# A change to a kernel

A Trainium2 kernel in raw Bass. Each change is traced through the code before it is run; then its result is given, and at the end why.

## The inputs

From the reference program:

~~~python
kernel_name = 'mk_xattn_ffn_d4_seqx_r8_a664a6'
~~~

The reference program's inputs, by name, type and shape:

~~~text
x: float32 [8, 128, 128]
ctx_1024: float32 [8, 128, 128]
mask_Bx1xSxS2_bk0: bool [8, 1, 128, 128]
L0_xattn_Wq: float32 [128, 128]
L0_xattn_Wk: float32 [128, 128]
L0_xattn_Wv: float32 [128, 128]
L0_xattn_Wo: float32 [128, 128]
L0_ffn_Ws: float32 [128, 8]
L0_ffn_bs: float32 [8]
L0_ffn_W1: float32 [8, 128, 512]
L0_ffn_b1: float32 [8, 512]
L0_ffn_W2: float32 [8, 512, 128]
L0_ffn_b2: float32 [8, 128]
L1_xattn_W_q: float32 [128, 128]
L1_xattn_W_k: float32 [128, 128]
L1_xattn_W_v: float32 [128, 128]
L1_xattn_W_proj: float32 [128, 128]
L1_xattn_b_proj: float32 [128]
L1_ffn_w_gate: float32 [384, 128]
L1_ffn_w_up: float32 [384, 128]
L1_ffn_w_down: float32 [128, 384]
L2_xattn_Wq: float32 [128, 128]
L2_xattn_bq: float32 [128]
L2_xattn_Wkv: float32 [128, 256]
L2_xattn_bkv: float32 [256]
L2_xattn_Wo: float32 [128, 128]
L2_xattn_bo: float32 [128]
L2_ffn_centroids: float32 [8, 128]
L2_ffn_ln_g: float32 [8, 128]
L2_ffn_ln_b: float32 [8, 128]
L2_ffn_W1: float32 [8, 128, 512]
L2_ffn_b1: float32 [8, 512]
L2_ffn_W2: float32 [8, 512, 128]
L2_ffn_b2: float32 [8, 128]
L3_xattn_Wq: float32 [16, 128, 8]
L3_xattn_bq: float32 [16, 8]
L3_xattn_Wk: float32 [16, 128, 8]
L3_xattn_bk: float32 [16, 8]
L3_xattn_Wv: float32 [16, 128, 8]
L3_xattn_bv: float32 [16, 8]
L3_xattn_Wo: float32 [128, 128]
L3_xattn_bo: float32 [128]
L3_ffn_routers: float32 [4, 128, 16]
L3_ffn_W1: float32 [16, 128, 512]
L3_ffn_W2: float32 [16, 512, 128]
~~~

## The kernel

This version passes the check below. Parts that the changes do not touch are left out, as marked.

~~~python
import concourse.bass as bass
from concourse import mybir
from contextlib import ExitStack
F32 = mybir.dt.float32
BF16 = mybir.dt.bfloat16
I32 = mybir.dt.int32
U32 = mybir.dt.uint32
U8 = mybir.dt.uint8
ALU = mybir.AluOpType
ACT = mybir.ActivationFunctionType
AX = mybir.AxisListType
P = 128
B = 8
D = 128
H, DH = 16, 8
# ... lines 16 to 20 left out
F = 512
FC = F // P
QF = 384
QC = QF // P
E8, E16 = 8, 16
# ... lines 26 to 33 left out
ORDER = [g for n in range(GS) for g in (n, GS + 2 * n, GS + 2 * n + 1)]
# ... lines 35 to 39 left out
FIRST = NG - 3
NT = 4
BITS = [26, 22, 18, 14, 10, 6, 2, 0]
# ... lines 43 to 66 left out
        self.before, self.par = before, par
# ... lines 68 to 80 left out
def build(nc, a, out):
    ctx = ExitStack()
    with ctx:
# ... lines 84 to 86 left out
        def S(name):
            if name not in sems:
                sems[name] = ctx.enter_context(nc.semaphore(name))
            return sems[name]
# ... lines 91 to 103 left out
        scr = sb("scr", [P, 3 * QC * B * P])
        PT = [scr[:, 0:2048].rearrange("p (c n) -> p c n", c=2), scr[:, 6144:8192].rearrange("p (c n) -> p c n", c=2)]
        QT = scr[:, 2048:4096].rearrange("p (c b q) -> p c b q", c=2, b=B)
        Km = scr[:, 4096:6144].rearrange("p (u c v k) -> p u c v k", u=KB, c=2, v=2)
        hot = scr[:, 4096:8192].bitcast(BF16).rearrange("p (e b s) -> p e b s", e=E8, b=B)
        probs = scr[:, 4096:5120].rearrange("p (b e k) -> p b e k", b=B, e=E8)
        prob1 = probs[:, :, :, 0]
        same = scr[:, 9152:9216].bitcast(BF16)
        above = scr[:, 8192:8704].bitcast(BF16)
        tv = scr[:, 8704:8704 + E8 * B * 5 // 2].bitcast(BF16).rearrange("p (e b n) -> p e b n", e=E8, b=B)
        prest = scr[:, 8896:8896 + B * E8].rearrange("p (e b) -> p e b", e=E8)
        ties = scr[:, 8960:8960 + 3 * B * E8].rearrange("p (n b e) -> p n b e", n=3, b=B)
        brow = scr[0:2 * 8, 4096:4096 + P].rearrange("p (h r) -> p h r", h=HC)
        craw = scr[:, 0:B * D].rearrange("p (b d) -> p b d", b=B)
# ... lines 118 to 129 left out
        ident = sb("ident", [P, P])
# ... lines 131 to 146 left out
        big = sb("big", [P, 4 * E8 * F])
        wraw = big[:, 2 * E8 * F:2 * E8 * F + 1280].rearrange("p (n d) -> p n d", n=10)
        wqr = big[:, 2 * E8 * F + 1280:2 * E8 * F + 2432].rearrange("p (n k) -> p n k", n=3)
        W1 = {0: big[:, 0:E8 * F], 2: big[:, 2 * E8 * F:3 * E8 * F], 3: big[:, 0:E16 * F]}
        W2 = {0: big[:, E8 * F:2 * E8 * F], 2: big[:, 3 * E8 * F:4 * E8 * F], 3: big[:, E16 * F:2 * E16 * F]}
        b1r = sb("b1r", [P, E8, F])
        b2r = sb("b2r", [P, E8, D])
        nb1 = sb("nb1", [P, FC + 1, E8])
        nbd = scr[:, 8320:8320 + GD * (FC + 1) * NS].rearrange("p (q c u) -> p q c u", q=GD, c=FC + 1)
        b28 = sb("b28", [E8, D])
        b2p = sb("b2p", [E8, D])
        lnT = sb("lnT", [P, 2, E8])
        b8 = sb("b8", [E8, F])
# ... lines 160 to 171 left out
        before = sb("before", [P, E16 + 1])
# ... lines 173 to 175 left out
        iot = scr[:, 8448:8448 + P].bitcast(I32)
# ... lines 177 to 184 left out
        jcmp = scr[0:1, 7040:7040 + NB * E16].rearrange("p (j e) -> p j e", j=NB)
# ... lines 186 to 198 left out
        hb = sb("hb", [P, F])
        oU = hb
        hs = sb("hs", [P, F])
        hT = sb("hT", [P, F])
# ... lines 203 to 210 left out
        idx = sb("idx", [P, E8], I32)
        idxf = sb("idxf", [P, E8])
        rv = sb("rv", [P, E8])
        xn2 = scr[:, 2048:3072].rearrange("p (b d) -> p b d", b=B)
# ... lines 215 to 221 stand in the diff
        KTf = KT[:, :, :, :].rearrange("p c b k -> p (c b k)")
        W1d = [KTf[:, 0:2 * F], KTf[:, 2 * F:4 * F], scr[:, 7296:7296 + 2 * F],
               b2r[:, :, :].rearrange("p e d -> p (e d)")]
        W1x = [KTf[:, 0:2 * F], KTf[:, 2 * F:4 * F], x[:, :, :].rearrange("p b d -> p (b d)"),
               b2r[:, :, :].rearrange("p e d -> p (e d)")]
        W2d = [b1r[:, 2 * n:2 * n + 2, :].rearrange("p u f -> p (u f)") for n in range(4)]
        xsg = scr[:, 0:1024].rearrange("p (a d) -> p a d", a=XG)
        ysg = scr[:, 1024:1024 + NG * D].rearrange("p (a d) -> p a d", a=NG)
        yt = scr[:, 3072:4096].rearrange("p (b d) -> p b d", b=B)
        lane1 = scr[:, 4096:4608].bitcast(BF16).rearrange("p (s b) -> p s b", b=B)
        hsg = scr[:, 4608:5632].rearrange("p (a f) -> p a f", a=2)
        hTg = scr[:, 5632:6656].rearrange("p (a f) -> p a f", a=2)
        group1 = scr[:, 6656:6656 + B * NG // 2].bitcast(BF16).rearrange("p (b g) -> p b g", b=B)
        tokg = scr[:, 6720:6720 + B * NG].bitcast(BF16).rearrange("p (b n g) -> p b n g", b=B, n=2)
        rows = scr[:, 0:NG * RW].rearrange("p (g c) -> p g c", g=NG)
        lanen = scr[:, 3120:3888].bitcast(BF16).rearrange("p (s b) -> p s b", b=NG)
        groupn = scr[:, 3888:3960].bitcast(BF16).rearrange("p (b g) -> p b g", b=NG)
        fromg = scr[:, 3960:4104].bitcast(BF16).rearrange("p (b n g) -> p b n g", b=NG, n=2)
        wg = scr[:, 4104:4320].bitcast(BF16).rearrange("p (b g n) -> p b g n", b=NG, n=3)
# ... lines 241 to 248 left out
        xr_d = nc.dram_tensor("xr_d", (B * P + P, RW), F32, kind="Internal").ap()
        y0_d = nc.dram_tensor("y0_d", (NG * P + P, RW), F32, kind="Internal").ap()
        y1_d = nc.dram_tensor("y1_d", (NG * P + P, RW), F32, kind="Internal").ap()
        rows_from = [xr_d, y0_d, y1_d, y0_d]
        rows_to = [y0_d, y1_d, y0_d]
# ... lines 254 to 259 stand in the diff
        am = sb("am", [P, 7])
        qs = sb("qs", [P, 4, 2])
        qo = sb("qo", [P, 3, 2])
        QG, QU, QV = (scr[:, QC * B * P * n:QC * B * P * (n + 1)].rearrange("p (c t) -> p c t", c=QC) for n in range(3))
        QGi, QUi, QVi = (t.bitcast(I32) for t in (QG, QU, QV))
        PAIRS = [slice(2 * c, 2 * c + 2) for c in range(QC)]
        GU = [(0, 0, 0), (1, 2, 0), (2, 4, 0), (0, 1, 1), (1, 3, 1), (2, 5, 1)]
        magic, unmagic = wrc[:, 0:1], wrc[:, 1:2]
        psum = ctx.enter_context(nc.psum_tensor("psum", [P, 8, 512], F32))
        bank = [psum[:, n, :] for n in range(8)]
# ... lines 270 to 316 left out
        def act_xT(act, L, k):
            t = XT_PARTS[k]
            act.wait_ge(S("xT_ps"), 5 * CHOICE[L] + k + 2)
            act.activation(xnT[:, P * t.start:P * t.stop], bank[XT_BANK[k]][:, 0:P * len(t)], ACT.Copy
                           ).then_inc(S("xT_copied"), 1)
        def act_attention(act, L):
            n0 = B * L
            def copies(dst, src_sem, done, row, which):
                for n in which:
                    h, c = n // 2, n % 2
                    act.wait_ge(S(src_sem), 4 * L + n + 1)
                    act.activation(dst[:, c, 4 * h:4 * h + 4, :].rearrange("p b k -> p (b k)"), bank[4 + n],
                                   ACT.Identity, bias=bcol[:, row, c:c + 1]).then_inc(S(done), 1)
            def exp(i, c):
# ... lines 331 to 333 left out
                act.activation(PT[i % 2][:, c, :], pair(WU), ACT.Exp, scale=SCALE
                               ).then_inc(S(f"exp{c}"), 1)
            def copy_oU(i):
# ... lines 337 to 339 left out
                act.activation(oU[:, :], bank[6], ACT.Copy).then_inc(S("oU_copied"), 1)
            def copy_oT(i):
                act.wait_ge(S("oT_ps"), n0 + i + 1)
                act.activation(oT[:, :], outs(i)[:, 0:P], ACT.Copy).then_inc(S("oT_copied"), 1)
            copies(KT, "k_ps", "k_copied", 4 + L, range(4))
            for n in range(2):
                act.wait_ge(S("xnT_ps"), 2 * XT[L] + n + 1)
                act.activation(xnT[:, 512 * n:512 * n + 512], bank[6 * n], ACT.Copy).then_inc(S("xnT_copied"), 1)
# ... lines 348 to 362 left out
        def tile_stats(dve, tiles, src):
            for b in tiles:
                last = dve.bn_stats(stats[:, b, :], src[:, b, :])
            return last
        def part_variance(dve, link, n, i, last):
            link(dve, last)
            for b in PARTS[n][i]:
                last = dve.bn_aggr(mv[:, b, :], stats[:, b, :])
            last.then_inc(S("var_ready"), 1)
        def normalise_tiles(dve, n, i, src, dst, tiles):
            dve.wait_ge(S("rstd_ready"), part(n, i))
            for b in tiles:
                dve.tensor_scalar(dst[:, b, :], src[:, b, :], mv[:, b, 0:1], rstd[:, b:b + 1],
                                  ALU.subtract, ALU.mult).then_inc(S("xn_ready"), 1)
        def sum_and_normalise(dve, link, n, add):
            for i, tiles in enumerate(HALVES):
                add(i)
                part_variance(dve, link, n, i, tile_stats(dve, tiles, x))
            for i, tiles in enumerate(HALVES):
                normalise_tiles(dve, n, i, x, xn, tiles)
        def dve_values(dve, L):
            if L > 0:
                dve.wait_ge(S("ld_bo"), 16 * 5)
            for n in range(2):
                dve.wait_ge(S("v_ps"), 2 * L + n + 1)
                src = bank[2 + n].rearrange("p (b h d) -> p b h d", b=4, h=H)
                dst = Va[:, 4 * n:4 * n + 4, :, 0:DH]
                if L in VB:
                    for b in range(4):
                        last = dve.tensor_tensor(dst[:, b], src[:, b],
                                                 bv[:, VB[L], :].rearrange("p (h d) -> p h d", h=H), ALU.add)
                else:
                    last = dve.tensor_copy(dst, src)
            last.then_inc(S("v_copied"), 1)
        def dve_attention(dve, link, L):
# ... lines 398 to 450 left out
            for i in range(B + 2):
# ... lines 452 to 464 left out
                if i >= B:
                    dve.wait_ge(S("x_res"), n0 + i - 2)
                    last = tile_stats(dve, [i - 3], x)
                if i == B:
                    part_variance(dve, link, n, 0, last)
# ... lines 470 to 482 left out
                if 2 < i < B:
                    dve.wait_ge(S("x_res"), n0 + i - 2)
                    last = tile_stats(dve, [i - 3], x)
# ... lines 486 to 502 left out
        def unread(pe, b, n):
            for _ in range(n):
                pe.matmul(bank[b], identb[:, :], spareb, start=True, stop=True)
        def unread_beside(pe, n):
            for _ in range(n):
                pe.matmul(bank[6][:, 256:512], identb[:, :], spareb[:, 0:256], start=False, stop=True, skip_group_check=True)
        def pe_xnT(pe, ready, n):
            for b in range(B):
                if b == ENDED[0].stop:
                    unread(pe, 5, 5)
                pe.wait_ge(S(ready), n + b + 1)
                ins = pe.transpose(bank[b // 4][:, P * (b % 4):P * (b % 4) + P], xn[:, b, :], ident[:, :])
                if b % 4 == 3:
                    ins.then_inc(S("xnT_ps"), 1)
        def pe_attention(pe, L):
            n0 = B * L
            if L == 1:
                pe.wait_ge(S("ld_wv"), 64)
                pe.wait_ge(S("fill_ready"), 2)
# ... lines 522 to 528 stand in the diff
            def project(w, src, n):
                h, c = n // 2, n % 2
                return pe.matmul(bank[4 + n], w[:, L, HC * c:HC * c + HC, :].rearrange("p h r -> p (h r)"),
                                 src[:, 512 * h:512 * h + 512], start=True, stop=True)
            def phase(p, n):
# ... lines 534 to 549 left out
                if scoring:
                    for s in (n, n + 2):
                        rows = slice(32 * s, 32 * s + 32)
                        ins = pe.matmul(bank[2 * c + s // 2][:, 2 * P * n:2 * P * n + 2 * P], QT[rows, c, i, :],
                                        Km[rows, i % KB, c, :, :].rearrange("p v k -> p (v k)"),
                                        start=n == 0, stop=L > 1, skip_group_check=True)
                    if n == 1 and L != 1:
                        ins.then_inc(S(f"scores{c}"), 1)
                if weighing:
                    for v in range(2):
                        for s in (1 - n, 3 - n):
                            rows = slice(32 * s, 32 * s + 32)
                            k = P * (2 * (1 - n) + v)
                            ins = pe.matmul(bank[WU + s // 2][:, k:k + P], Km[rows, j % KB, d, v, :], Qa[rows, d, :],
                                            start=n == 0 and v == 0, stop=L > 0, skip_group_check=True)
# ... lines 565 to 569 left out
                if scoring and L == 1:
                    for r in range(2):
                        ins = pe.matmul(bank[2 * c + r].rearrange("p (j k) -> p j k", j=4), identb[:, :],
                                        fill[:, i, :].unsqueeze(1).to_broadcast([P, 4, P]),
                                        start=False, stop=True, skip_group_check=True)
                    ins.then_inc(S(f"scores{c}"), 1)
                if weighing and L == 0:
                    for r in range(2):
                        for v in range(HV):
                            k = P * (HV * r + v)
                            ins = pe.matmul(bank[WU + r][:, P * v:P * v + P], ind[:, j % 2, d, k:k + P], identb[:, :],
                                            start=False, stop=True, skip_group_check=True)
                    ins.then_inc(S(f"weights_ps{d}"), 1)
            def mask_zeros(i, c):
                pe.wait_ge(S(f"zeros{c}"), i + 1)
                for r in range(2):
                    ins = pe.matmul(bank[2 * c + r], identb[:, :], ind[:, i % 2, c, 512 * r:512 * r + 512],
                                    start=False, stop=True, skip_group_check=True)
                ins.then_inc(S(f"masked{c}"), 1)
            def turn_maxima(i):
# ... lines 590 to 593 left out
                for c in range(2):
                    ins = pe.transpose(bank[7][:, P * c:P * c + P], Mpf[:, P * c:P * c + P], ident[:, :])
# ... lines 596 to 609 left out
            def turn_outputs(i):
# ... lines 611 to 615 left out
                for g in range(4):
                    ins = pe.transpose(turned(i)[:, P * g:P * g + P], oU[:, P * g:P * g + P], ident[:, :])
                ins.then_inc(S("avs_ps"), 1)
            def out_transpose(i):
                pe.wait_ge(S("o_ready"), n0 + i + 1)
                pe.transpose(outs(i)[:, 0:P], o_sb[:, :], ident[:, :]).then_inc(S("oT_ps"), 1)
# ... lines 622 to 625 left out
            def turn(n):
                for b in HALVES[n]:
                    pe.wait_ge(S("xn_ready"), XR[L] + b + 1)
                    ins = pe.transpose(bank[6 * n][:, P * (b % 4):P * (b % 4) + P], xn[:, b, :], ident[:, :])
# ... lines 630 to 639 left out
                if b % 4 == 3:
                    ins.then_inc(S("v_ps"), 1)
            if L == 1:
                pe.wait_ge(S("x_combined"), 2)
# ... lines 644 to 650 stand in the diff
            pe.wait_ge(S("k_copied"), 4 * L + 3)
            turn(1)
            pe.wait_ge(S("q_copied"), 4 * L + 1)
            phase(0, 0)
# ... lines 655 to 669 left out
            for i in range(B):
# ... lines 671 to 674 left out
                if i == B - 1 and L == 1:
                    unread(pe, 0, 4)
# ... lines 677 to 683 left out
                if i == 0 and L > 0:
                    unread(pe, 6, 4)
# ... lines 686 to 694 left out
                if i == 0 and L > 0:
                    pe.wait_ge(S("qa_ready"), n0 + 2)
                    unread(pe, 7, 2)
                if i == B - 1 and L == 1:
                    unread(pe, 0, 2)
                if i > 0:
                    turn_outputs(i - 1)
            def turn_x(k):
                t = XT_PARTS[k]
                pe.wait_ge(S("x_res"), n0 + t.stop)
                for b in t:
                    ins = pe.transpose(bank[XT_BANK[k]][:, P * (b - t.start):P * (b - t.start) + P], x[:, b, :], ident[:, :])
# ... lines 707 to 729 left out
            else:
                unread(pe, 0, 2)
            turn_outputs(B - 1)
            out_project(B - 2)
            if L in CHOICE:
                turn_x(1)
                unread(pe, 6, 2)
            else:
                unread(pe, 0, 4)
# ... lines 739 to 741 left out
            else:
                unread(pe, 0, 2)
# ... lines 744 to 750 left out
            else:
                unread(pe, 0, 3)
        def steps(nb, first, last, step):
            for j in range(first, last):
# ... lines 755 to 757 left out
        def pe_blocks(pe, m, pick):
            n0 = m.before
            w1, w2 = W1[m.layer], W2[m.layer]
            def tokens(j, p):
# ... lines 762 to 764 left out
                pe.transpose(bank[0][:, 0:P], xs[:, p, :], ident[:, :]).then_inc(S("xsT_ps"), 1)
            def hidden(j, p):
                e = expert(pe, m, j)
                pe.wait_ge(S("xsT_copied"), n0 + j + 1)
                pe.matmul(bank[1], xsT[:, p, :], w1[:, bass.ds(e * F, F)], start=True, stop=True
# ... lines 770 to 806 left out
        def act_blocks(act, m):
            n0 = m.before
            def hidden(j, p):
# ... lines 810 to 812 left out
                act.activation(hs[:, :], hb[:, :], ACT.Gelu_apprx_tanh).then_inc(S("h_ready"), 1)
# ... lines 814 to 817 left out
        def dve_blocks(dve, link, m, hots, chosen):
            n0 = m.before
            def copy_hT(j):
# ... lines 821 to 823 left out
                dve.tensor_copy(hT[:, :], bank[2]).then_inc(S("hT_copied"), 1)
# ... lines 825 to 937 left out
        def dve_digits(dve, link):
# ... lines 939 to 943 left out
            for r in range(WHOLE):
                last = dve.tensor_scalar(kvm[:, r:r + 1], kv[:, r + 1:r + 2], -2.0 ** BITS[r], None, ALU.add)
# ... lines 946 to 1076 left out
        def act_later_weights(act):
            act.wait_ge(S("late_ps"), 1)
            for n, dst in enumerate((wq[:, 1, :, 0:DH], wk[:, 1, :, 0:DH])):
                act.activation(dst, bank[2][:, P * n:P * n + P].rearrange("p (h d) -> p h d", h=H), ACT.Copy)
            act.activation(wv[:, 1, :], bank[2][:, 2 * P:3 * P], ACT.Copy)
            act.activation(wo[:, 1, :], bank[2][:, 3 * P:4 * P], ACT.Copy).then_inc(S("late_copied"), 1)
            act.wait_ge(S("late_ps"), 2)
            act.activation(lnT[:, :, :].rearrange("p n e -> p (n e)"), bank[3][:, 0:2 * E8], ACT.Copy)
            act.activation(nb1[:, FC, :], bank[3][:, 0:E8], ACT.Copy)
            act.activation(rw[:, 1, :], bank[3][:, 2 * E8:3 * E8], ACT.Copy).then_inc(S("late_copied"), 1)
            for n in range(3):
                act.wait_ge(S("late_ps"), n + 3)
                act.activation(wqT[:, n, :], bank[[0, 1, 5][n]][:, 0:QF], ACT.Copy).then_inc(S("late_copied"), 1)
        def act_keep(act):
            act.wait_ge(S("late_ps"), 6)
            act.activation(keepT[:, :, :], psum[:, 2:4, :].rearrange("p a (b q) -> p (a b) q", b=4), ACT.Copy, scale=-1.0 / FILL, bias=1.0).then_inc(S("late_copied"), 1)
        def scale_of(k):
            return qs[:, k, :] if k < 3 else qo[:, k - 3, :]
        def dve_scale(dve, link, k, unit=None):
            if unit is not None:
                link(dve, dve.tensor_scalar(am[:, 4:5], unit, 1.0 / QMAX, None, ALU.mult))
            dst = scale_of(k)
            dve.wait_ge(S("max_all_ps"), k + 1)
            link(dve, dve.tensor_reduce(am[:, 5:6], bank[7][:, 0:P], AX.X, ALU.max))
            by = 1.0 / QMAX if unit is None else am[:, 4:5]
            link(dve, dve.tensor_scalar(dst[:, 0:1], am[:, 5:6], by, TINY, ALU.mult, ALU.max))
            ins = dve.reciprocal(dst[:, 1:2], dst[:, 0:1])
            if unit is not None:
                link(dve, ins)
                ins = dve.tensor_scalar(dst[:, 1:2], dst[:, 1:2], unit, None, ALU.mult)
            ins.then_inc(S("q_scale"), 1)
            dve.wait_ge(S("q_scale"), k + 1)
            return dst
        def pe_scale(pe, k):
            pe.wait_ge(S("row_max"), k + 1)
            pe.matmul(bank[7][:, 0:P], am[:, 6:7].to_broadcast([P, P]), ident[:, :], start=True, stop=True
                      ).then_inc(S("max_all_ps"), 1)
        def dve_quantised(dve, link):
# ... lines 1115 to 1124 left out
            dve.wait_ge(S("act_scaled"), 1)
            dve.tensor_scalar(h1, h1, MAGIC, None, ALU.subtract).then_inc(S("xnT_copied"), 1)
            def row_max_products(which):
                for n in range(6):
                    dve.wait_ge(S("gu_ps"), 6 * which + n + 1)
                    c, k, h = GU[n] if which == 0 else GU[n // 2 + 3 * (n % 2)]
                    last = dve.tensor_reduce(rs[:, n:n + 1], bank[k], AX.X, ALU.max, apply_absolute_value=True)
                link(dve, last)
# ... lines 1133 to 1137 left out
            def marked(c):
                dve.wait_ge(S("gate_taken"), 1)
                dve.wait_ge(S("sigmoid_whole"), c + 1)
                return dve.scalar_tensor_tensor(QV[:, c, :], QVi[:, c, :], 65535.0, QGi[:, c, :], ALU.min, ALU.mult)
            def largest(c):
                return dve.tensor_reduce(rs[:, c:c + 1], QV[:, c, :], AX.X, ALU.max, apply_absolute_value=True)
            def largest_of_all():
                dve.tensor_reduce(am[:, 6:7], rs[:, 0:QC], AX.X, ALU.max).then_inc(S("row_max"), 1)
# ... lines 1146 to 1149 left out
            for c in range(1, QC):
                link(dve, marked(c))
                last = largest(c)
            link(dve, last)
# ... lines 1154 to 1156 left out
            for c in range(QC):
                if c == 0:
                    link(dve, dve.tensor_scalar(QVi[:, c, :], QV[:, c, :], qv[:, 1:2], None, ALU.mult))
                else:
                    dve.wait_ge(S("act_scaled"), c + 1)
                dve.wait_ge(S("up_taken"), c + 1)
                link(dve, dve.tensor_tensor(QV[:, c, :], QVi[:, c, :], QUi[:, c, :], ALU.mult))
                last = largest(c)
            link(dve, last)
# ... lines 1166 to 1168 left out
            for v in (QV[:, 0, 0:512], QV[:, 0, 512:1024], QV[:, 1, :]):
# ... lines 1170 to 1177 left out
        def act_quantised(act):
            act.activation(spare[:, :], half[:, 0:1], ACT.Sigmoid)
            act.wait_ge(S("xnT_ps"), 6)
            act.wait_ge(S("q_scale"), 1)
            act.activation(xnT[:, 512:1024], bank[1], ACT.Identity, scale=scale_of(0)[:, 1:2], bias=magic
                           ).then_inc(S("act_scaled"), 1)
            act.wait_ge(S("gu_ps"), 6)
            act.wait_ge(S("q_scale"), 2)
            qg = scale_of(1)
            for c in range(1, QC):
                act.activation(QGi[:, c, :].rearrange("p (h n) -> p h n", h=2), psum[:, PAIRS[c], :], ACT.Copy,
                               scale=qg[:, 1:2]).then_inc(S("gate2_taken"), 1)
            for c in range(QC):
# ... lines 1191 to 1194 left out
                act.activation(QV[:, c, :], QGi[:, c, :], ACT.Sigmoid, scale=qg[:, 0:1]).then_inc(S("act_step"), 1)
                act.wait_ge(S("act_step"), c + 1)
                act.activation(QVi[:, c, :], QV[:, c, :], ACT.Copy, scale=65536.0).then_inc(S("sigmoid_whole"), 1)
            act.wait_ge(S("q_scale"), 3)
# ... lines 1199 to 1204 stand in the diff
            act.wait_ge(S("b1_folded_ps"), 2)
# ... lines 1206 to 1221 stand in the diff
            pool.wait_ge(S("b1z_clear"), 2)
            pool.tensor_copy(lnz[:, :, E8 - 1], lnT[:, 1, :]).then_inc(S("b1z_clear"), 1)
            pool.tensor_copy(lanesx[:, :, :], lanes[:, :].unsqueeze(2).to_broadcast([P, P, NG]))
        def pe_quantised(pe):
            def fold_b1_rows(experts):
                y = bank[6][0:E8, :]
                for e in experts:
                    if e == 0:
                        pe.matmul(y, ident[0:E8, 0:E8], b8[:, :], start=True, stop=False)
                        pe.wait_ge(S("b1z_clear"), 3)
                    ins = pe.matmul(y, lnz[:, e, E8 - 1 - e:2 * E8 - 1 - e], W1[2][:, F * e:F * e + F],
                                    start=False, stop=e == E8 - 1)
                    if e == E8 - 1:
                        ins.then_inc(S("b1_folded_ps"), 1)
            def turn_b1():
                pe.wait_ge(S("b1_copied"), 1)
                for c in range(FC):
# ... lines 1239 to 1255 stand in the diff
                          ).then_inc(S("gu_ps"), 1)
            pe.wait_ge(S("ld_e2"), 16 * (1 + FC))
            pe.wait_ge(S("ld_b2"), 32)
            pe.wait_ge(S("oU_copied"), 2 * B)
# ... lines 1260 to 1269 left out
            for c in range(QC):
# ... lines 1271 to 1275 left out
                product(1, c + 3)
            pe_scale(pe, 2)
            fold_b1_rows(range(E8 - 2))
            pe_scale(pe, 3)
# ... lines 1280 to 1290 stand in the diff
                elif c == 1:
                    pe.wait_ge(S("o_whole"), 3)
                else:
                    pe.wait_ge(S("act_scaled"), 4)
                for b in HALVES[n]:
                    ins = pe.matmul(bank[n][:, P * (b % 4):P * (b % 4) + P], QV[:, c, P * b:P * b + P],
                                    wqT[:, 2, P * c:P * c + P], start=c == 0 and b % 4 == 0, stop=c == QC - 1,
                                    skip_group_check=True)
                if c == QC - 1:
# ... lines 1300 to 1317 left out
        def staged_experts(engine, li, d):
            if d % 2 == 0:
                _, group_experts[engine] = nc.values_load_multi_w_load_instructions(
                    be[0:1, 2 * d:2 * d + NS], engines=[engine], min_val=0, max_val=LAY[li + 1].E - 1,
                    skip_runtime_bounds_check_because="a count of at most E experts, clamped to E - 1 when written")
            return group_experts[engine][2 * (d % 2):2 * (d % 2) + 2]
        def weights(w, ring, li, g, u):
            q = order(li)[g]
            if q < GS:
                return w[LAY[li + 1].layer][:, F * (NS * q + u):F * (NS * q + u) + F]
            return ring[(2 * (q - GS) + u // 2) % len(ring)][:, F * (u % 2):F * (u % 2) + F]
# ... lines 1329 to 1342 left out
        def act_stage(act, li, d):
# ... lines 1344 to 1348 left out
            for u, e in enumerate(staged_experts(mybir.EngineType.Activation, li, d)):
                ins = act.activation(W2d[d % len(W2d)][:, F * u:F * u + F], W2[k.layer][:, bass.ds(e * F, F)], ACT.Copy)
            ins.then_inc(S("w2_staged"), 1)
        def act_steps(act, li, hidden, outputs):
# ... lines 1353 to 1356 left out
            for t in range(nb + 2):
                if t < nb:
                    hidden(t)
                if t > 1 and outputs is not None:
# ... lines 1361 to 1364 left out
        def act_routed(act):
            def normalise_again(i):
                act.wait_ge(S("norm2_ready"), i + 1)
                for b in PARTS[XL[2] + 1][i]:
                    act.activation(xn2[:, b, :], x[:, b, :], ACT.Identity, scale=s2[:, b:b + 1], bias=m2[:, b:b + 1]
                                   ).then_inc(S("xn2_ready"), 1)
            normalise_again(0)
            for n in range(2):
# ... lines 1373 to 1381 stand in the diff
                act.wait_ge(S("h_ps"), n + 1)
# ... lines 1383 to 1388 stand in the diff
            act_steps(act, -1, hidden, outputs)
        def act_layer(act, li):
            k = LAY[li + 1]
            nt = OLD[li]
            if li == 0:
                act.wait_ge(S("norm2_ready"), len(ENDED) + 1)
                for b in range(EARLY, 6):
                    act.activation(xn[:, b, :], x[:, b, :], ACT.Identity, scale=rstd[:, b:b + 1], bias=m2[:, b:b + 1]
                                   ).then_inc(S("xn2_ready"), 1)
# ... lines 1398 to 1400 left out
            if li == 0:
                act.wait_ge(S("ld_e3"), 16 * (1 + FC))
# ... lines 1403 to 1408 left out
            def outputs(g):
# ... lines 1410 to 1412 left out
                act.activation(rows[:, g, 0:D], bank[[5, 7][g % 2]][:, 0:D], ACT.Copy,
                               scale=wslot[:, ORDER[g]:ORDER[g] + 1]).then_inc(S("y_ready"), 1)
            act_steps(act, li, hidden, outputs if li < NT - 1 else None)
        def pool_routed(pool):
# ... lines 1417 to 1435 left out
            def columns(q):
                for d in (2 * q, 2 * q + 1):
                    for u, e in enumerate(staged_experts(mybir.EngineType.Pool, -1, d)):
# ... lines 1439 to 1452 left out
        def pool_layer(pool, link, li):
# ... lines 1454 to 1480 left out
            last = li == NT - 1
            for g in range(NG):
# ... lines 1483 to 1487 left out
                if last and g == 8:
                    numbers(0)
                gather(g)
                if last and g >= 8:
                    scatter(g - 8)
            if last:
# ... lines 1494 to 1527 left out
        def dve_stage(dve, li, d):
# ... lines 1529 to 1535 left out
            for u, e in enumerate(staged_experts(mybir.EngineType.DVE, li, d)):
                ins = dve.tensor_copy((W1d if li < 0 else W1x)[d % len(W1d)][:, F * u:F * u + F], W1[k.layer][:, bass.ds(e * F, F)])
# ... lines 1538 to 1540 left out
        def dve_routed(dve, link):
# ... lines 1542 to 1569 left out
            def copy_xsT(g):
# ... lines 1571 to 1577 left out
                dve.tensor_tensor(blocks(xsT[:, g % 2, :]), blocks(bank[0][:, 0:P]),
                                  lane_columns(g)[:, FC, :].unsqueeze(2).to_broadcast([P, NS, SB]), ALU.mult
                                  ).then_inc(S("xsT_copied"), 1)
            def copy_hT(g):
# ... lines 1582 to 1585 left out
                b = lane_columns(g)[:, 0:FC, :]
                four = lambda t: t.rearrange("p (c u s) -> p c u s", c=FC, u=NS)
                dve.tensor_tensor(four(hTg[:, g % 2, :]), four(bank[[3, 6][g % 2]]),
                                  b.unsqueeze(3).to_broadcast([P, FC, NS, SB]), ALU.max).then_inc(S("hT_copied"), 1)
# ... lines 1590 to 1593 left out
            for t in range(k.nb + 1):
                if t > 0:
                    copy_hT(t - 1)
                if t + 1 < k.nb:
                    copy_xsT(t + 1)
# ... lines 1599 to 1611 stand in the diff
                h = slice(4 * n, 4 * n + 4)
                link(dve, dve.tensor_tensor(x[:, h, :], x[:, h, :], yt[:, h, :], ALU.add))
            sum_and_normalise(dve, link, XL[3], add)
        def dve_choose(dve, link, li, part, tiles):
            E, n, b0 = E16, len(tiles), tiles[0]
# ... lines 1617 to 1633 left out
        def dve_layer(dve, link, li):
# ... lines 1635 to 1658 left out
            if li == 0:
                last = dve_choose(dve, link, li, 0, range(B))
            else:
# ... lines 1662 to 1664 left out
                last = dve_choose(dve, link, li, 1, range(FIRST, NG))
            last.then_inc(S("onehot"), 1)
# ... lines 1667 to 1692 left out
            if li == 0:
                dve.wait_ge(S("ld_e3"), 16 * (1 + FC))
# ... lines 1695 to 1731 left out
        def pe_turn_hidden(pe, li, g):
# ... lines 1733 to 1736 left out
            for c in range(FC):
                ins = pe.transpose(bank[[3, 6][g % 2]][:, P * c:P * c + P], hsg[:, g % 2, P * c:P * c + P], ident[:, :])
            ins.then_inc(S("hT_ps"), 1)
        def pe_outputs(pe, li, g):
# ... lines 1741 to 1748 left out
            for c in range(FC):
                for u in range(NS):
                    ins = pe.matmul(bank[[5, 7][g % 2]][SB * u:SB * u + SB, 0:D],
                                    hTg[:, g % 2, P * c + SB * u:P * c + SB * u + SB],
                                    weights(W2, W2d, li, g, u)[:, P * c:P * c + D],
                                    start=c == 0, stop=c == FC - 1, skip_group_check=True)
            ins.then_inc(S("y_ps"), 1)
        def pe_tokens(pe, li, g, buffer):
            pe.wait_ge(S(f"rows_in{g % XG}"), rows_in(li, g))
            pe.wait_ge(S("xsT_copied"), chain_group(li, g))
            pe.transpose(bank[0][:, 0:P], buffer, ident[:, :]).then_inc(S("xsT_ps"), 1)
        def pe_routed(pe):
            k = M1
            unread(pe, 2, 4)
            pe_counts(pe, k, E8)
            for b in range(B):
                ins = pe.matmul(bank[6 + b // 4][0:E8, P * (b % 4):P * (b % 4) + P], ohb[:, E8 * b:E8 * b + E8],
# ... lines 1766 to 1781 stand in the diff
                pe.matmul(bank[4][:, 256:256 + NG], identb[:, :], blank[:, n, :], start=n == 0, stop=False)
            for b in range(B):
                for n in range(2):
# ... lines 1785 to 1793 stand in the diff
                    pe_hidden(pe, -1, t)
                if 0 < t <= k.nb:
# ... lines 1796 to 1803 stand in the diff
            E = E16
            def turn_rows(g):
                n = chain_group(li, g)
                pe.wait_ge(S("y_ready"), n + 1)
                pe.transpose(bank[[5, 7][g % 2]][:, P:2 * P], rows[:, g, 0:D], ident[:, :]).then_inc(S("yT_ps"), 1)
# ... lines 1809 to 1816 left out
            if li == 0:
                unread(pe, 6, 4)
            else:
                unread(pe, 6, 6)
# ... lines 1821 to 1829 left out
            unread(pe, 6, 18)
# ... lines 1831 to 1839 left out
            unread(pe, 6, 14)
            if li == 0:
                pe.wait_ge(S("ld_e3"), 16 * (1 + FC))
# ... lines 1843 to 1874 left out
        def load_experts(sp, L):
# ... lines 1876 to 1878 left out
            for c in range(FC):
                sp.dma_start(W2[L].rearrange("p (e c d) -> p e c d", e=E8, c=FC)[:, :, c, :],
                             a[k + "W2"][:, P * c:P * c + P, :].rearrange("e p d -> p e d")
                             ).then_inc(S(f"ld_e{L}"), 16)
        @block.sync
        def _(sp):
# ... lines 1885 to 1895 left out
            for n, k in enumerate(["w_gate", "w_up"]):
                sp.dma_start(wqr[:, n, :].rearrange("p (t i) -> p t i", t=QC),
# ... lines 1898 to 1904 left out
            for n, k in enumerate(["W_q", "W_k", "W_v", "W_proj"]):
                sp.dma_start(wraw[:, 6 + n, :], a["L1_xattn_" + k]).then_inc(S("ld_wt"), 16)
            for n, k in enumerate(["ln_g", "ln_b", "centroids"]):
# ... lines 1908 to 1919 left out
            for n, k in enumerate(["L1_xattn_b_proj", "L2_xattn_bo", "L3_xattn_bo"]):
# ... lines 1921 to 1931 left out
            sp.dma_start(b28[:, :], a["L2_ffn_b2"]).then_inc(S("ld_b2"), 16)
            sp.wait_ge(S("consts"), 2)
            sp.dma_start(xn_d[B * P:B * P + P, :], hT[:, 0:D]).then_inc(S("spare_cleared"), 16)
# ... lines 1935 to 1947 left out
            for t in ENDED:
                sp.wait_ge(S("xn2_ready"), t.stop)
# ... lines 1950 to 1962 left out
            sp.wait_ge(S("xn2_ready"), B + 6 - EARLY)
# ... lines 1964 to 1970 left out
        def _(pool):
            link = Link(S("pool_step"))
            def pad(entries):
                for name, layer, n in entries:
                    dst = (wq if name == "wq" else wk)[:, layer, :, 0:DH]
                    pool.tensor_copy(dst, wraw[:, n, :].rearrange("p (h d) -> p h d", h=H)).then_inc(S("w_pad"), 1)
# ... lines 1977 to 2000 left out
            pool.tensor_copy(identb[:, :], ident[:, :]).then_inc(S("consts"), 1)
            pool.memset(ones[:, :], 1.0)
            pool.memset(onesb[:, :], 1.0)
            pool.memset(hT[:, :], 0.0).then_inc(S("consts"), 1)
# ... lines 2005 to 2062 left out
        def _(act):
# ... lines 2064 to 2066 left out
            for n in range(2):
                act.wait_ge(S("ctx_ps"), n + 1)
                act.activation(ctxT[:, 512 * n:512 * n + 512], bank[n], ACT.Copy).then_inc(S("ctx_copied"), 1)
# ... lines 2070 to 2107 left out
        def _(pe):
# ... lines 2109 to 2122 left out
            for L in range(4):
                pe_attention(pe, L)
                if L == 0:
                    pe.wait_ge(S("ld_b0"), 64)
                    pe.wait_ge(S("ld_e0"), 16 * (1 + FC))
# ... lines 2128 to 2158 left out
~~~

## The check

Each version is built for the chip and then run in the instruction-level simulator with its race detector on. The run must end, and the outputs must be finite and agree with the reference within bounds. A version can fail by a data race, a semaphore race, a deadlock, NaN or inf, wrong values, a read of memory that it has not written, or a refusal by the build. The simulator fills memory that was never written with NaN and refuses most reads of bytes that still belong to an earlier tile. The race detector takes semaphore waits and drains, with what follows from them, as order. Queue order serves between TensorE's matmuls and transposes, except in the row-tile case below; on another engine it does not order a compute instruction's write after an earlier compute instruction's read, whatever the distance. It also counts as data races, when nothing orders them, two engines on one PSUM bank and 32-partition quadrant, reads included; two matmuls from different row tiles of one tiling mode into one bank and quadrant; and two Pool instructions in which different Q7 cores both read or both write the same 16 partitions, the cores being counted from each operand's start partition. A wait on an engine's compute instruction covers its earlier compute instructions. Most reads of SBUF or PSUM bytes last written under another tensor's name are refused, padding included.

## Change 1, to the kernel above

~~~diff
--- before.py
+++ after.py
@@ -215,7 +215,6 @@
         toki = scr[:, 0:B * P].bitcast(I32)
         tokf = scr[:, 1024:1024 + B * P]
         oh = scr[:, 2048:4096].rearrange("p (a t) -> p a t", a=2)
-        ohT = scr[0:E8, 1024:1024 + B * P]
         b1z = hT[:, 0:FC * E8 * (2 * E8 - 1)].rearrange("p (c e z) -> p c e z", c=FC, e=E8)
         lnz = hs[:, 0:E8 * (2 * E8 - 1)].rearrange("p (e z) -> p e z", e=E8)
         b1rows = hb[0:E8, :]
@@ -254,6 +253,7 @@
         wqT = sb("wqT", [P, 3, QF])
         wqTf = wqT[:, :, :].rearrange("p n k -> p (n k)")
         ranked = wqTf[:, 0:NG * E16]
+        ohT = wqTf[0:E8, 0:B * P]
         erevn = wqTf[:, NG * E16:2 * NG * E16].rearrange("p (b e) -> p b e", b=NG)
         wsc = sb("wsc", [P, 36])
         wrc = sb("wrc", [P, 36])
@@ -522,7 +522,7 @@
                 pe.wait_ge(S("w_pad"), len(PAD))
                 pe.wait_ge(S("late_copied"), 1)
             if L == 2:
-                pe.wait_ge(S("b2_folded"), 1)
+                pe.wait_ge(S("b1_copied"), 2)
             if L == 3:
                 pe.wait_ge(S("y_ready"), M0.nb + M1.nb)
                 pe.wait_ge(S("hT_copied"), M0.nb + M1.nb)
@@ -644,7 +644,8 @@
             for n in range(2, 4):
                 project(wk, ctxT, n).then_inc(S("k_ps"), 1)
             if L == 3:
-                unread(pe, 0, 16)
+                pe.wait_ge(S("x_plus"), 1)
+                unread(pe, 0, 14)
             turn(0)
             queries(0)
             queries(1)
@@ -1199,6 +1200,9 @@
             for c in range(QC):
                 act.activation(QUi[:, c, :].rearrange("p (h n) -> p h n", h=2), psum[:, PAIRS[c], :], ACT.Copy,
                                scale=scale_of(2)[:, 1:2]).then_inc(S("up_taken"), 1)
+            act.wait_ge(S("q_scale"), 4)
+            for c in range(1, QC):
+                act.activation(QVi[:, c, :], QV[:, c, :], ACT.Copy, scale=scale_of(3)[:, 1:2]).then_inc(S("act_scaled"), 1)
             b1p = bank[6][:, 0:FC * E8].rearrange("p (c e) -> p c e", c=FC)
             act.wait_ge(S("b1_folded_ps"), 1)
             act.activation(b1rows, bank[6][0:E8, :], ACT.Copy).then_inc(S("b1_copied"), 1)
@@ -1206,16 +1210,11 @@
             act.activation(nb1[:, 0:FC, :], b1p, ACT.Copy, scale=-1.0)
             act.wait_ge(S("b1z_clear"), 1)
             act.activation(b1z[:, :, :, E8 - 1], b1p, ACT.Copy).then_inc(S("b1_copied"), 1)
-            act.wait_ge(S("q_scale"), 4)
-            for c in range(1, QC):
-                act.activation(QVi[:, c, :], QV[:, c, :], ACT.Copy, scale=scale_of(3)[:, 1:2]).then_inc(S("act_scaled"), 1)
             act.wait_ge(S("q_scale"), 5)
             act.activation(QV[:, 2, :], QV[:, 2, :], ACT.Identity, scale=scale_of(4)[:, 1:2], bias=magic
                            ).then_inc(S("act_step"), 1)
             act.wait_ge(S("act_step"), QC + 1)
             act.activation(QV[:, 2, :], QV[:, 2, :], ACT.Identity, bias=unmagic).then_inc(S("act_scaled"), 1)
-            act.wait_ge(S("b2_folded_ps"), 1)
-            act.activation(b2p[:, :], bank[6][0:E8, P:P + D], ACT.Copy).then_inc(S("b2_folded"), 1)
         def pool_quantised(pool):
             pool.memset(hT[:, :], 0.0).then_inc(S("b1z_clear"), 1)
             pool.memset(hs[:, :], 0.0).then_inc(S("b1z_clear"), 1)
@@ -1239,17 +1238,6 @@
                     ins = pe.matmul(bank[6][:, E8 * c:E8 * c + E8], b1rows[:, P * c:P * c + P], ident[0:E8, 0:E8],
                                     start=True, stop=True)
                 ins.then_inc(S("b1_folded_ps"), 1)
-            def fold_b2(experts):
-                y = bank[6][0:E8, P:P + D]
-                for e in experts:
-                    if e == 0:
-                        pe.wait_ge(S("b1_copied"), 2)
-                        pe.matmul(y, ident[0:E8, 0:E8], b28[:, :], start=True, stop=False, skip_group_check=True)
-                    for c in range(FC):
-                        ins = pe.matmul(y, b1z[:, c, e, E8 - 1 - e:2 * E8 - 1 - e], W2[2][:, F * e + P * c:F * e + P * c + D],
-                                        start=False, stop=e == E8 - 1 and c == FC - 1, skip_group_check=True)
-                    if e == E8 - 1:
-                        ins.then_inc(S("b2_folded_ps"), 1)
             def product(which, n):
                 c, k, h = GU[n]
                 pe.matmul(bank[k], wqT[:, which, P * c:P * c + P], xnT[:, 512 * h:512 * h + 512], start=True, stop=True
@@ -1280,11 +1268,9 @@
             pe.wait_ge(S("up_taken"), QC)
             fold_b1_rows(range(E8 - 2, E8))
             turn_b1()
-            unread(pe, 5, 4)
-            fold_b2(range(E8 - 2))
-            unread(pe, 5, 3)
+            unread(pe, 5, 15)
             pe_scale(pe, 4)
-            fold_b2(range(E8 - 2, E8))
+            unread(pe, 5, 7)
             for c, n in ((0, 0), (0, 1), (1, 0), (2, 0), (1, 1), (2, 1)):
                 if c == 0:
                     pe.wait_ge(S("o_whole"), n + 1)
@@ -1373,9 +1359,6 @@
                 act.wait_ge(S("ohT_ps"), n + 1)
                 act.activation(ohT[:, 512 * n:512 * n + 512], bank[6 + n][0:E8, :], ACT.Copy).then_inc(S("ohT_copied"), 1)
             normalise_again(1)
-            for n, dst in enumerate((hs, hT)):
-                act.wait_ge(S("bias_ps"), n + 1)
-                act.activation(dst[:, :], bank[6 + n], ACT.Copy).then_inc(S("bias_copied"), 1)
             act.wait_ge(S("ld_e2"), 16 * (1 + FC))
             def hidden(g):
                 n = chain_group(-1, g)
@@ -1383,6 +1366,9 @@
                 if g > 1:
                     act.wait_ge(S("hT_ps"), n - 1)
                 act.activation(hsg[:, g % 2, :], bank[1 + g % 2], ACT.Copy).then_inc(S("h_ready"), 1)
+                if g == 3:
+                    act.wait_ge(S("b2_folded_ps"), 1)
+                    act.activation(b2p[:, :], bank[7][0:E8, P:P + D], ACT.Copy).then_inc(S("b2_folded"), 1)
             def outputs(g):
                 act.wait_ge(S("y_ps"), chain_group(-1, g) + 1)
                 act.activation(ysg[:, g, :], bank[[5, 7][g % 2]][:, 0:D], ACT.Copy).then_inc(S("y_ready"), 1)
@@ -1599,13 +1585,18 @@
                 for d in range(2, 2 * GD):
                     if ready[d] == t:
                         dve_stage(dve, -1, d)
-            dve.wait_ge(S("bias_copied"), 2)
+            dve.wait_ge(S("xn2_ready"), B)
             for t in ([xn[:, 0:4, :].rearrange("p b d -> p (b d)"), xn[:, 4:8, :].rearrange("p b d -> p (b d)")],
-                      [hs[:, :], hT[:, :]]):
+                      [bank[0], bank[1]]):
                 for n in range(2):
+                    if t[n] is bank[n]:
+                        dve.wait_ge(S("bias_ps"), n + 1)
                     xv = x[:, 4 * n:4 * n + 4, :].rearrange("p b d -> p (b d)")
                     last = dve.tensor_tensor(xv, xv, t[n], ALU.add)
-                link(dve, last)
+                if t[1] is not bank[1]:
+                    link(dve, last)
+            last.then_inc(S("x_plus"), 1)
+            dve.wait_ge(S("x_plus"), 1)
             dve_values(dve, 3)
             def add(n):
                 dve.wait_ge(S(f"yt_ld{n}"), 16)
@@ -1766,16 +1757,24 @@
                                 identb[:, :], start=True, stop=True)
                 if b % 4 == 3:
                     ins.then_inc(S("ohT_ps"), 1)
-            pe.wait_ge(S("b2_folded"), 1)
+            def fold_b2(experts):
+                y = bank[7][0:E8, P:P + D]
+                for e in experts:
+                    if e == 0:
+                        pe.wait_ge(S("ohT_copied"), 2)
+                        pe.matmul(y, ident[0:E8, 0:E8], b28[:, :], start=True, stop=False, skip_group_check=True)
+                    for c in range(FC):
+                        ins = pe.matmul(y, b1z[:, c, e, E8 - 1 - e:2 * E8 - 1 - e], W2[2][:, F * e + P * c:F * e + P * c + D],
+                                        start=False, stop=e == E8 - 1 and c == FC - 1, skip_group_check=True)
+                    if e == E8 - 1:
+                        ins.then_inc(S("b2_folded_ps"), 1)
             def biases(n):
-                pe.wait_ge(S("ohT_copied"), n + 1)
                 for b in HALVES[n]:
-                    ins = pe.matmul(bank[6 + n][:, P * (b % 4):P * (b % 4) + P], ohT[:, P * b:P * b + P], b2p[:, :],
+                    ins = pe.matmul(bank[n][:, P * (b % 4):P * (b % 4) + P], ohT[:, P * b:P * b + P], b2p[:, :],
                                     start=True, stop=True)
                 ins.then_inc(S("bias_ps"), 1)
-            unread(pe, 2, 4)
-            biases(0)
-            unread(pe, 2, 4)
+            unread(pe, 2, 3)
+            fold_b2(range(2))
             pe.wait_ge(S("lane1_ready"), 1)
             pe.wait_ge(S("tokg_ready"), k.route + 1)
             for n in range(2):
@@ -1785,9 +1784,7 @@
                     ins = pe.matmul(bank[4][:, 256:256 + NG], lane1[:, :, b], tokg[:, b, n, :],
                                     start=False, stop=b == B - 1 and n == 1)
             ins.then_inc(S("tok_ps"), 1)
-            biases(1)
-            unread(pe, 2, 6)
-            pe.wait_ge(S("bias_copied"), 2)
+            fold_b2(range(2, 5))
             pe_tokens(pe, -1, 0, xsg[:, 0, :])
             for t in range(k.nb + 2):
                 if t < k.nb:
@@ -1796,8 +1793,14 @@
                     pe_turn_hidden(pe, -1, t - 1)
                 if t + 1 < k.nb:
                     pe_tokens(pe, -1, t + 1, xsg[:, (t + 1) % XG, :])
+                if t < 3:
+                    fold_b2(range(5 + t, 6 + t))
+                if t == 3:
+                    pe.wait_ge(S("b2_folded"), 1)
                 if t > 1:
                     pe_outputs(pe, -1, t - 2)
+            biases(0)
+            biases(1)
         def pe_layer(pe, li):
             k = LAY[li + 1]
             nt = OLD[li]
~~~

### Trace

**Step 1, the hunks in order.**
- `ohT` moves from `scr[0:E8, 1024:2048]` to `wqTf[0:E8, 0:B * P]`.
- PE attention L=2 waits `b1_copied` 2 instead of `b2_folded` 1. L=3 waits the new `x_plus` before its bank 0 filler.
- `act_quantised`: the `scale_of(3)` pass moves ahead of the b1 copies, and the b2p copy leaves.
- `pe_quantised`: `fold_b2` leaves and bank 5 fillers replace it.
- `act_routed`: the bias copies into `hs`/`hT` go, and a b2p copy from bank 7 appears at `g == 3`.
- `dve_routed`: waits `xn2_ready` B, adds banks 0 and 1 directly, and signals `x_plus`.
- `pe_routed`: `fold_b2` is spread over bank 7. `biases` moves to banks 0/1 after the groups.

**Step 2, size and owner of `ohT`.** `wqT` is [P, 3, 384], so `wqTf` has 1152 columns and 1024 fit. Only ACT writes the view, on partitions 0-7, before `biases` reads it. The earlier readers of `wqT` are the quantised matmuls. ACT waits `ohT_ps`, a later PE increment, so those reads are covered. `ranked` and `erevn` share bytes with it. Their printed use is with E16, so is a write possible before `biases`? The choice for layer 3 sits in `dve_layer`, after `dve_routed`, where DVE has waited `bias_ps` 2. The bytes stay one tensor's throughout. The old place lay under `ysg` (`scr[:, 1024:...]`), which ACT fills during the groups, so a late read there would have been spoiled; the new place avoids that.

**Step 3, reordered ACT work in the quantised part.** Could `act.wait_ge(S("q_scale"), 4)` before the b1 copy close a cycle? `q_scale` 4 needs `max_all_ps` 4 from `pe_scale(pe, 3)`, which PE issues after `fold_b1_rows(range(E8 - 2))`, before it waits `up_taken` and before `turn_b1`. PE's `row_max` 4 needs DVE's `marked` and `largest`, which rest on `sigmoid_whole`, already issued by ACT. The early fold waits `b1z_clear` 3, which Pool gives from `lnT`. Nothing there needs `b1_copied`. Then ACT takes `b1_folded_ps` 1, PE takes `b1_copied` 1 in `turn_b1`, ACT takes `b1_folded_ps` 2, and `pe_scale(4)` follows. `act_scaled` still counts 1, 2, 3, 4 in the same meaning: xnT half, c=1, c=2, final. No cycle appears.

**Step 4, fillers in bank 5.** `unread(pe, 5, 15)` follows `up_taken` QC, after which ACT has read banks 0-5. `unread(pe, 5, 7)` has no later printed reader in this part. The final products go to banks 0 and 1. Nothing touches bank 5 beside them.

**Step 5, the replaced wait at L=2.** `b2_folded` used to cover every ACT instruction of the part. PE itself waits `act_scaled` 4 at c=2, the last ACT instruction now. `b1_copied` has exactly two increments, and both bank 6 reads precede the second. Attention's writes to bank 6 are thereby ordered. The wait also makes `b1z` visible to PE.

**Step 6, life of `b1z`.** It lies in `hT[:, 0:480]` (4·8·15), and must now survive attention 2 until the routed fold. Besides ACT's copy into `b1z` itself, printed writers of `hT` are Pool's memsets, `dve_blocks` for layer 0, and the removed bias copy. In attention, `oU = hb` takes `hb` only. The routed groups write `hTg` and `hsg` in `scr`. Lines 203 to 210 and parts of attention are left out, so another alias cannot be excluded. `b28` and `b2p` are separate tensors. `W2[2]` (columns 24F to 32F of `big`) must hold until the fold ends, and `pe_outputs` reads it later still for direct groups.

**Step 7, the open accumulation in bank 7.** `NG` is 12: `lanen` has 1536 bf16 values, 128 by NG. PE waits `ohT_copied` 2, so ACT has finished with banks 6 and 7. Then e=0 starts with `start=True`, clearing bits of bank 7, quadrant 0. e=0,1 run; bank 4 gets the token products; e=2,3,4 run; tokens(0) writes bank 0. At t=0: hidden(0) in bank 1, tokens(1), e=5. t=1: hidden(1) in bank 2, turn(0) in bank 3, e=6. t=2: turn(1) in bank 6, e=7 with the increment, then `pe_outputs(0)` in bank 5. No printed write enters bank 7 between e=0 and e=7. The PSUM page of the Trainium skill says a second `first_mm` in one bank and quadrant would clear the open group's bits; here the first such write is outputs(1) at t=3, after `b2_folded`.

**Step 8, does the t=3 wait meet its increment?** ACT's t=2 trip runs hidden(2), then outputs(0), whose `y_ps` PE supplies at its t=2. ACT's t=3 hidden needs `h_ps` for group 3, which PE issues at the head of t=3, before its wait. It needs `hT_ps` n-1, the turn of group 1, from t=2. After that comes the b2p copy. PE's tokens(4) wait on DVE's copies, which need `turn_hidden(2)`, already issued. ACT reaches outputs(1) only afterwards. The handshake closes, and the copy does not share bank 7 with PE.

**Step 9, `biases` at the end.** Bank 0's last reader is DVE's `copy_xsT(9)`. The line inside `pe_hidden` is not printed, but hidden(9) consumes that result and outputs(9) comes after `hT_copied`, a later DVE instruction. Bank 1 last holds group 8, read by ACT before its turn, and group 9 uses bank 2. Each bias matmul is start and stop on its own 128 columns, so clearing bits costs nothing. Operands are K=8 at partition 0 with `b2p` [8, 128]: legal, and covered by `b2_folded` and `ohT_copied`.

**Step 10, the DVE addition.** The old wait protected ACT's reads of `x` in `normalise_again`; each tile increments `xn2_ready`, eight in all, so B covers them. PE's reads of `x` precede increments DVE already took in the groups. First pass: `t[n] is bank[n]` is false, two adds, then `link`. Second pass: the list holds the same objects, so it waits `bias_ps` 1, adds bank 0, waits 2, adds bank 1. PE may fill bank 1 while DVE reads bank 0, which are different banks. One PSUM input per instruction is allowed. `link` is skipped, and `x_plus` with its wait orders the following in-place adds.

**Step 11, PE at L=3.** Before `x_plus`, printed writes go to banks 4-7 (projections) and 2-3 (values). Bank 0 is touched by the filler after the wait. Bank 7's ACT readers are covered by `y_ready` M0.nb + M1.nb. DVE signals `x_plus` before `dve_values(dve, 3)`, and after the groups needs only `xn2_ready` and `bias_ps`, so no cycle forms. Printed waits on `bias_copied` are all removed.

**Step 12, weighing.** No fault stands in the printed lines. The riskiest access is the late read of `b1z` beside the bank 7 group; `b1_copied` 2 and the t=3 wait on `b2_folded` close its ordering, leaving only unseen aliases of `hT`. The forecast is that the version passes.

Verdict before the run: it passes the check (chance of passing: 83 in 100).

### Result

The version passed the check. It also gave the right result on a Trainium2 chip.

## Why change 1 passed

A near version failed with a data race:

~~~text
PsumBankConflict: PSUM bank conflict (core 0): PE WRITE(psum) and the earlier DVE READ(psum) both use PSUM bank 0, partitions 0-31, and nothing orders them: the earlier instruction is DVE instruction #694 and engine PE is only synchronized with DVE instructions through #691.
Prior Instruction I-5469 : DVE TensorTensor wait:S[bias_ps]>=1 out=[dt.float32@x_set:[[1024, 128], [1, 512]]] in=[dt.float32@x_set:[[1024, 128], [1, 512]], dt.float32@psum_set:[[4096, 128], [1, 512]]] op=AluOpType.add 
[cut]
~~~

From that version to this one:

~~~diff
--- before.py
+++ after.py
@@ -645,5 +645,6 @@
                 project(wk, ctxT, n).then_inc(S("k_ps"), 1)
             if L == 3:
-                unread(pe, 0, 16)
+                pe.wait_ge(S("x_plus"), 1)
+                unread(pe, 0, 14)
             turn(0)
             queries(0)
@@ -1593,5 +1594,8 @@
                     xv = x[:, 4 * n:4 * n + 4, :].rearrange("p b d -> p (b d)")
                     last = dve.tensor_tensor(xv, xv, t[n], ALU.add)
-                link(dve, last)
+                if t[1] is not bank[1]:
+                    link(dve, last)
+            last.then_inc(S("x_plus"), 1)
+            dve.wait_ge(S("x_plus"), 1)
             dve_values(dve, 3)
             def add(n):
~~~

The easiest place to break is PSUM bank 0 between the routed part and attention at L=3. After this change `biases(0)` leaves its result in `bank[0]`, and DVE adds it to `x` straight from there. Before the change ACT moved the bias products to `hs` and `hT`, so this DVE add never touched bank 0.

PE then runs ahead into attention, where the filler `unread(pe, 0, ...)` also writes bank 0. That matmul has no data dependence on the add. What orders it is `pe.wait_ge(S("x_plus"), 1)` before `unread(pe, 0, 14)`, with `last.then_inc(S("x_plus"), 1)` on the last add; a wait on a DVE instruction covers the earlier ones, so the bank 0 read is covered too.

The near version had `unread(pe, 0, 16)` and no such wait. Its message names DVE instruction #694, a TensorTensor add waiting for `bias_ps` 1 and reading PSUM, with PE synchronised only through #691. The PE instruction is cut from the message; it is likely the first filler, since `turn(0)` waits for `xn_ready`.

The deciding rule is from the check and the Trainium skill's PSUM page: two engines on one bank and quadrant need an order, reads included.

The trace in hindsight. The forecast was right. Step 11 decided it: "Bank 0 is touched by the filler after the wait", though step 12 ranked the `b1z` read as riskier.

Step 5 is false in "both bank 6 reads precede the second": ACT reads bank 6 three times (`b1rows`, `nb1`, `b1z`), and the third carries the second increment. Step 8 is false in "which need `turn_hidden(2)`": tokens(4) needs the copy for group 3, which follows `copy_hT(1)`, so the turn of group 1.

Steps 8 and 9 rest on the unprinted `chain_group`; step 9 also on unprinted waits in `pe_hidden` and `pe_outputs`. Step 10's claim about PE's reads of `x` is a guess. The pass settles the open doubt about aliases of `hT`.

To carry over. When a change lets an engine read a result directly from a PSUM bank instead of from an SBUF copy, look for the next TensorE write to that bank, throwaway filler matmuls included, and find the wait that puts it after the read.
